# A change to a kernel

A Trainium2 kernel in Tile for eight cores. Each change is traced through the code before it is run; then its result is given, and at the end why.

## The inputs

From the reference program:

~~~python
kernel_name = 'mk_adaln_d1_jaxref_r4_47b42b'
~~~

The reference program's inputs, by name, type and shape, before any split over the cores:

~~~text
L0_attn_input_: bfloat16 [4, 512, 512]
L0_attn_in_proj_w: bfloat16 [3136, 512]
L0_attn_conv1d_weight: bfloat16 [2048, 1, 4]
L0_attn_conv1d_bias: bfloat16 [2048]
L0_attn_z_bias: bfloat16 [1024]
L0_attn_D: bfloat16 [64]
L0_attn_out_proj_w: bfloat16 [512, 1024]
L0_ffn_weight: bfloat16 [512, 512]
L0_ffn_bias: bfloat16 [512]
L0_c: bfloat16 [4, 512]
L0_wmod: bfloat16 [512, 3072]
~~~

## The kernel

This version passes the check below.

~~~python
import numpy as np
import ml_dtypes
import concourse.bass as bass
import concourse.tile as tile
from concourse import mybir
from concourse.libnrt import ArmIdentity
from concourse.kernels.custom_comms.operand import get_peer_info
F32 = mybir.dt.float32
BF = mybir.dt.bfloat16
AF = mybir.ActivationFunctionType
OP = mybir.AluOpType
ET = mybir.EngineType
NARMS = 128
BIG = 1.0e30
def input_shard_spec():
    ab = ("core_a", "core_b")
    return {
        "L0_attn_input_": (ab, None, None),
        "L0_c": (ab, None),
    }
I32 = mybir.dt.int32
def _consts():
    bf = ml_dtypes.bfloat16
    i = np.arange(128)
    same = (i[:, None] // 64) == (i[None, :] // 64)
    tri = ((i[:, None] <= i[None, :]) & same).astype(np.float32)
    striu = ((i[:, None] > i[None, :]) & same).astype(np.float32)
    ind = np.zeros((128, 2, 128), np.float32)
    ind[:64, 0, :] = 1.0
    ind[64:, 1, :] = 1.0
    f32c = np.concatenate([tri, striu, ind.reshape(128, 256)], axis=1)
    ohe = np.zeros((64, 4, 128), np.float32)
    for g in range(4):
        for m in range(128):
            ohe[(m // 16) * 4 + g, g, m] = -1.0
            ohe[32 + (m // 16) * 4 + g, g, m] = -1.0
    roh = np.zeros((16, 8, 64), np.float32)
    for r in range(16):
        roh[r, r % 8, :] = 1.0
    lc = np.zeros((68, 2, 64), np.float32)
    for k in range(64):
        lc[k, :, k + 1:] = 0.0
        for z in range(64):
            if z > k:
                lc[k, :, z] = -BIG
    for cp in range(2):
        for hl in range(2):
            lc[64 + cp * 2 + hl, cp, :] = -1.0
    return f32c, ohe.reshape(64, 512).astype(bf), roh.reshape(16, 512).astype(bf), lc.reshape(68, 128).astype(bf)
def kernel(tc, ins, outs):
    nc = tc.nc
    x_d = ins["L0_attn_input_"]
    w_d = ins["L0_attn_in_proj_w"]
    cw_d = ins["L0_attn_conv1d_weight"]
    cb_d = ins["L0_attn_conv1d_bias"]
    zb_d = ins["L0_attn_z_bias"]
    D_d = ins["L0_attn_D"]
    wo_d = ins["L0_attn_out_proj_w"]
    wf_d = ins["L0_ffn_weight"]
    fb_d = ins["L0_ffn_bias"]
    c_d = ins["L0_c"]
    wm_d = ins["L0_wmod"]
    out_d = outs[0]
    f32c_np, ohe_np, roh_np, lc_np = _consts()
    f32c_d = nc.inline_tensor(f32c_np)
    ohe_d = nc.inline_tensor(ohe_np)
    roh_d = nc.inline_tensor(roh_np)
    lc_d = nc.inline_tensor(lc_np)
    scr = nc.dram_tensor("s_scr", (64, 512), BF)
    par_s = nc.sync.partition_id() % 2
    par_g = nc.gpsimd.partition_id() % 2
    par_p = nc.tensor.partition_id() % 2
    ds = bass.ds
    arms = [ArmIdentity(k, n=NARMS) for k in range(NARMS)]
    by_logical = {a.logical: a for a in arms}
    groups = [list(range(8))]
    def peer(arm, r):
        base = arm.logical - arm.logical % 8
        return get_peer_info(arm.pa, by_logical[base + r].pa)
    from contextlib import ExitStack
    with ExitStack() as es:
        sb = es.enter_context(tc.sbuf_pool(name="sb", bufs=1))
        wk = es.enter_context(tc.sbuf_pool(name="wk", bufs=2))
        ps = es.enter_context(tc.psum_pool(name="ps", bufs=8))
        rg = sb.tile([128, 2, 4, 128], BF, name="rg")
        fin = sb.tile([128, 8, 2, 512], BF, name="fin")
        cc = es.enter_context(tc.collective(replica_groups=groups, shared_outs=[rg[:], fin[:]], sems=4))
        es.enter_context(tc.manual_schedule(engines={ET.PE, ET.Activation, ET.DVE, ET.SP}))
        def pf(name):
            return ps.tile([128, 512], F32, name=name, tag="b")
        def pb(name):
            return ps.tile([128, 1024], BF, name=name, tag="b")
        V, A, G = nc.vector, nc.scalar, nc.gpsimd
        x = sb.tile([128, 4, 512], BF, name="x", tag="m_x")
        x_v = x_d[0].rearrange("(t p) d -> p t d", p=128)
        cT = sb.tile([128, 4], BF, name="cT")
        A.dma_start(out=cT[:], in_=c_d[0].rearrange("(k p) -> p k", p=128))
        nc.sync.dma_start(out=x[:, 0:2], in_=x_v[:, 0:2])
        nc.sync.dma_start(out=x[:, 2:4], in_=x_v[:, 2:4])
        wn = sb.tile([128, 12, 512], BF, name="wn", tag="m_wn")
        wdt = sb.tile([32, 512], BF, name="wdt")
        def wload(dst, base, blocks, step):
            nc.sync.dma_start(
                out=dst,
                in_=w_d[ds(base + par_s * step, blocks * 128), :].rearrange("(b p) d -> p b d", p=128),
            )
        wload(wn[:, 4:6, :], 1024, 2, 256)
        wload(wn[:, 6:8, :], 1536, 2, 256)
        nc.sync.dma_start(out=wdt[:], in_=w_d[ds(3072 + par_s * 32, 32), :])
        wm1 = sb.tile([128, 4, 1024], BF, name="wm1", tag="m_w1")
        wm_v = wm_d.rearrange("(k p) e -> p k e", p=128)
        nc.sync.dma_start(out=wm1[:, 0:2], in_=wm_v[:, 0:2, 0:1024])
        nc.sync.dma_start(out=wm1[:, 2:4], in_=wm_v[:, 2:4, 0:1024])
        wload(wn[:, 0:4, :], 0, 4, 512)
        f32c = sb.tile([128, 512], F32, name="f32c")
        nc.sync.dma_start(out=f32c[:], in_=f32c_d[:, :])
        tri = f32c[:, 0:128]
        striu = f32c[:, 128:256]
        wload(wn[:, 8:12, :], 2048, 4, 512)
        R = sb.tile([84, 16, 512], BF, name="R")
        L = sb.tile([84, 16, 128], BF, name="L")
        nc.sync.dma_start(out=R[68:84], in_=roh_d[:, :].unsqueeze(1).to_broadcast([16, 16, 512]))
        nc.sync.dma_start(out=L[0:68], in_=lc_d[:, :].unsqueeze(1).to_broadcast([68, 16, 128]))
        ohe_t = sb.tile([64, 4, 128], BF, name="ohe")
        nc.sync.dma_start(out=ohe_t[:].rearrange("p g m -> p (g m)"), in_=ohe_d[:, :])
        cw = sb.tile([128, 8, 4], BF, name="cw")
        cbt = sb.tile([128, 8], BF, name="cbt")
        zbt = sb.tile([128, 4], BF, name="zbt")
        ident = sb.tile([128, 128], BF, name="ident")
        G.memset(ident[:], 1.0)
        G.affine_select(out=ident[:], in_=ident[:], pattern=[[-1, 128]], compare_op=OP.is_equal,
                        fill=0.0, base=0, channel_multiplier=1)
        regions = ((4, 2, 1024, 256), (6, 2, 1536, 256), (0, 4, 0, 512))
        for (o, n, base, step) in regions:
            G.dma_start(out=cw[:, o:o + n, :],
                        in_=cw_d[ds(base + par_g * step, n * 128), 0, :].rearrange("(b p) k -> p b k", p=128))
        for (o, n, base, step) in regions:
            G.dma_start(out=cbt[:, o:o + n],
                        in_=cb_d[ds(base + par_g * step, n * 128)].rearrange("(b p) -> p b", p=128))
        G.dma_start(out=zbt[:], in_=zb_d[ds(par_g * 512, 512)].rearrange("(b p) -> p b", p=128))
        Db = sb.tile([128, 32], BF, name="Db")
        G.dma_start(out=Db[:], in_=D_d[ds(par_g * 32, 32)].partition_broadcast(128))
        fbt = sb.tile([128, 4], BF, name="fbt")
        G.dma_start(out=fbt[:], in_=fb_d[:].rearrange("(b p) -> p b", p=128))
        raw = sb.tile([128, 8, 515], BF, name="raw")
        G.memset(raw[:, :, 0:3], 0.0)
        dg = sb.tile([128, 32, 128], BF, name="dg")
        for (o, n) in ((4, 4), (0, 4)):
            G.affine_select(
                out=dg[:, o * 4:(o + n) * 4, :],
                in_=cw[:, o:o + n, :].rearrange("p b k -> p (b k)").unsqueeze(2).to_broadcast([128, n * 4, 128]),
                pattern=[[0, n * 4], [-1, 128]], compare_op=OP.is_equal, fill=0.0, base=0,
                channel_multiplier=1,
            )
        cbf = sb.tile([128, 8], F32, name="cbf")
        G.tensor_copy(out=cbf[:], in_=cbt[:])
        zbf = sb.tile([128, 4], F32, name="zbf")
        G.tensor_copy(out=zbf[:], in_=zbt[:])
        Xp = sb.tile([128, 4, 16, 64], BF, name="Xp")
        G.memset(Xp[:], 0.0)
        won = sb.tile([128, 2, 4, 512], BF, name="won")
        wo_v = wo_d.rearrange("(b p) e -> p b e", p=128)
        nc.sync.dma_start(out=won[:, 0], in_=wo_v[:, :, ds(par_s * 512, 512)])
        nc.sync.dma_start(out=won[:, 1], in_=wo_v[:, :, ds((1 - par_s) * 512, 512)])
        wm2 = sb.tile([128, 4, 2048], BF, name="wm2")
        nc.sync.dma_start(out=wm2[:], in_=wm_v[:, :, 1024:3072])
        wfn = sb.tile([128, 4, 512], BF, name="wfn")
        nc.sync.dma_start(out=wfn[:], in_=wf_d.rearrange("(b p) e -> p b e", p=128))
        xm = sb.tile([128, 2, 512], BF, name="xm")
        for r in range(2):
            nc.sync.dma_start(out=xm[:, r, :], in_=x_d[0, ds(r * 256 + par_s * 128, 128), :])
        scT = sb.tile([128, 4], BF, name="scT")
        A.activation(out=scT[:], in_=cT[:], func=AF.Silu)
        V.tensor_copy(out=R[0:64].rearrange("k a (h s) -> k (a h) s", s=64),
                      in_=ident[0:64, 0:64].unsqueeze(1).to_broadcast([64, 128, 64]))
        def rsqrt(var, n, nm):
            v = sb.tile([128, n], F32, name="rv" + nm)
            y = sb.tile([128, n], F32, name="ry" + nm)
            t = sb.tile([128, n], F32, name="rt" + nm)
            yi = sb.tile([128, n], I32, name="ri" + nm)
            V.tensor_scalar(out=v[:], in0=var, scalar1=1e-5, scalar2=None, op0=OP.add)
            V.tensor_scalar(out=yi[:], in0=v[:].bitcast(I32), scalar1=1, scalar2=None, op0=OP.arith_shift_right)
            V.tensor_scalar(out=yi[:], in0=yi[:], scalar1=-1.0, scalar2=float(0x5F3759DF), op0=OP.mult, op1=OP.add)
            g = yi[:].bitcast(F32)
            for it in range(2):
                V.tensor_tensor(out=t[:], in0=g, in1=g, op=OP.mult)
                V.scalar_tensor_tensor(out=t[:], in0=t[:], scalar=-0.5, in1=v[:], op0=OP.mult, op1=OP.mult)
                V.scalar_tensor_tensor(out=y[:], in0=t[:], scalar=1.5, in1=g, op0=OP.add, op1=OP.mult)
                g = y[:]
            return y
        st1 = sb.tile([128, 4, 6], F32, name="st1")
        mv1 = sb.tile([128, 4, 2], F32, name="mv1")
        for t in range(4):
            V.bn_stats(out=st1[:, t, :], in_=x[:, t, :])
        for t in range(4):
            V.bn_aggr(out=mv1[:, t, :], in_=st1[:, t, :])
        rs1 = rsqrt(mv1[:, :, 1], 4, "a")
        nm1 = sb.tile([128, 4], F32, name="nm1")
        V.scalar_tensor_tensor(out=nm1[:], in0=mv1[:, :, 0], scalar=-1.0, in1=rs1[:], op0=OP.mult, op1=OP.mult)
        xn = sb.tile([128, 4, 512], BF, name="xn", tag="m_xn")
        for t in (0, 1, 2):
            V.tensor_scalar(out=xn[:, t, :], in0=x[:, t, :], scalar1=rs1[:, t:t + 1], scalar2=nm1[:, t:t + 1],
                            op0=OP.mult, op1=OP.add)
        def evac(eng, out, in_):
            if eng is A:
                A.copy(out=out, in_=in_)
            else:
                V.tensor_copy(out=out, in_=in_)
        WT = sb.tile([128, 4, 1536], BF, name="WT")
        wtd = sb.tile([128, 4, 32], BF, name="wtd")
        def wtrans(bp, eng):
            tps = pb("wtps")
            v = tps[:].rearrange("p (b k q) -> p b k q", b=2, k=4)
            for b2 in range(2):
                for k in range(4):
                    nc.tensor.transpose(v[:, b2, k, :], wn[:, bp * 2 + b2, k * 128:(k + 1) * 128], ident[:])
            evac(eng, WT[:, :, bp * 256:(bp + 1) * 256].rearrange("p k (b q) -> p b k q", b=2), v)
        wtrans(2, A)
        wtrans(3, A)
        tpd = pb("wtps")
        vd = tpd[:, 0:128].rearrange("p (k q) -> p k q", k=4)
        for k in range(4):
            nc.tensor.transpose(vd[:, k, :], wdt[:, k * 128:(k + 1) * 128], ident[0:32, 0:32])
        A.copy(out=wtd[:], in_=vd)
        A.activation(out=xn[:, 3, :], in_=x[:, 3, :], func=AF.Identity, scale=rs1[:, 3:4], bias=nm1[:, 3:4])
        hv = []
        for tp in range(2):
            tps = pb("hps")
            v = tps[:].rearrange("p (t k q) -> p t k q", t=2, k=4)
            hv.append(v)
            for t2 in range(2):
                for k in range(4):
                    nc.tensor.transpose(v[:, t2, k, :], xn[:, tp * 2 + t2, k * 128:(k + 1) * 128], ident[:])
        mps = pf("mps")
        for k in range(4):
            for j in range(8):
                nc.tensor.matmul(mps[:, j:j + 1], lhsT=wm1[:, k, j * 128:(j + 1) * 128], rhs=scT[:, k:k + 1],
                                 start=(k == 0 and j == 0), stop=(k == 3), skip_group_check=True)
        mod1 = sb.tile([128, 8], F32, name="mod1")
        V.tensor_copy(out=mod1[:, 0:4], in_=mps[:, 0:4])
        V.tensor_scalar(out=mod1[:, 4:8], in0=mps[:, 4:8], scalar1=1.0, scalar2=None, op0=OP.add)
        hT = sb.tile([128, 4, 512], BF, name="hT", tag="m_h")
        for k in range(4):
            for tp in range(2):
                o = hT[:, k, tp * 256:(tp + 1) * 256].rearrange("p (t q) -> p t q", t=2)
                if tp == 1 and k in (1, 3):
                    A.activation(out=o, in_=hv[tp][:, :, k, :], func=AF.Identity, scale=mod1[:, 4 + k:5 + k],
                                 bias=mod1[:, k:k + 1])
                else:
                    V.tensor_scalar(out=o, in0=hv[tp][:, :, k, :], scalar1=mod1[:, 4 + k:5 + k],
                                    scalar2=mod1[:, k:k + 1], op0=OP.mult, op1=OP.add)
        dps = pf("dps")
        dpv = dps[:, 0:128].rearrange("p (t h) -> p t h", t=4)
        for t in range(4):
            for k in range(4):
                nc.tensor.matmul(dpv[:, t, :], lhsT=hT[:, k, t * 128:(t + 1) * 128], rhs=wtd[:, k, :],
                                 start=(k == 0), stop=(k == 3))
        dt = sb.tile([128, 4, 32], F32, name="dt")
        dtf = dt[:].rearrange("p t h -> p (t h)")
        A.activation(out=dtf, in_=dps[:, 0:128], func=AF.Softplus)
        cv = sb.tile([128, 8, 512], BF, name="cv")
        zs = sb.tile([128, 4, 512], BF, name="zs")
        bs = cv[:, 4:6, :]
        cs = cv[:, 6:8, :]
        def proj(e, eng):
            p1 = pf("p1")
            for k in range(4):
                nc.tensor.matmul(p1[:], lhsT=WT[:, k, e * 128:(e + 1) * 128], rhs=hT[:, k, :], start=(k == 0), stop=(k == 3))
            if e < 8:
                evac(eng, raw[:, e, 3:515], p1[:])
            else:
                A.activation(out=zs[:, e - 8, :], in_=p1[:], func=AF.Silu, bias=zbf[:, e - 8:e - 7])
        def conv(e):
            p2 = pf("p2")
            for k in range(4):
                nc.tensor.matmul(p2[:], lhsT=dg[:, e * 4 + k, :], rhs=raw[:, e, k:k + 512], start=(k == 0), stop=(k == 3))
            A.activation(out=cv[:, e, :], in_=p2[:], func=AF.Silu, bias=cbf[:, e:e + 1])
        dt2 = sb.tile([128, 4, 2, 8, 4], F32, name="dt2")
        ST = sb.tile([64, 512], BF, name="ST")
        dec = sb.tile([128, 2, 4, 2, 8], F32, name="dec")
        decs = sb.tile([128, 4, 32], F32, name="decs")
        rdt = sb.tile([128, 4, 32], F32, name="rdt")
        def cums():
            for a in range(2):
                V.tensor_copy(out=dt2[:, :, a], in_=dt[:].rearrange("p t (g h) -> p t h g", g=4))
            sps = pf("sps")
            for t in range(4):
                nc.tensor.matmul(sps[0:64, t * 128:(t + 1) * 128],
                                 lhsT=dt2[:, t].rearrange("p a h g -> p (a h g)"), rhs=tri, start=True, stop=True)
            V.tensor_copy(out=ST[:], in_=sps[0:64, :])
            V.tensor_tensor(out=ST[32:64, :], in0=sps[32:64, :], in1=ST[32:64, :], op=OP.subtract)
            nc.sync.dma_start(out=scr[:, :], in_=ST[:])
            nc.sync.dma_start(out=L[68:84].rearrange("p a z -> p (a z)"),
                              in_=scr[:, :].rearrange("(a g) t -> a (g t)", g=4))
            for hl in range(2):
                for cp in range(2):
                    row = 64 + cp * 2 + hl
                    nc.sync.dma_start(
                        out=R[row:row + 1, :, :].rearrange("o a (h s) -> o a h s", s=64),
                        in_=bass.AP(tensor=scr, offset=hl * 16384 + cp * 64, ap=[[16384, 1], [128, 16], [2048, 8], [1, 64]]))
        tps_ = []
        def totals():
            tp_ = pf("tot")
            tps_.append(tp_)
            tv = tp_[:, 0:256].rearrange("p (c n) -> p c n", c=2)
            for cp in range(2):
                nc.tensor.matmul(tv[:, cp, :], lhsT=f32c[:, 256 + cp * 128:384 + cp * 128], rhs=dtf, start=True, stop=True)
            nc.tensor.matmul(tp_[:, 256:384], lhsT=striu, rhs=dtf, start=True, stop=True)
            for g2 in range(2):
                for cp in range(2):
                    src = tv[g2 * 64:(g2 + 1) * 64, cp, :].rearrange("p (t a b h) -> p t a b h", t=4, a=2, b=2)
                    A.activation(out=dec[g2 * 64:(g2 + 1) * 64, cp], in_=src[:, :, :, g2, :], func=AF.Exp, scale=-1.0)
            A.activation(out=decs[:].rearrange("p t h -> p (t h)"), in_=tp_[:, 256:384], func=AF.Exp, scale=-1.0)
            V.reciprocal(out=rdt[:], in_=dt[:])
            V.tensor_tensor(out=rdt[:], in0=rdt[:], in1=Db[:].unsqueeze(1).to_broadcast([128, 4, 32]), op=OP.mult)
        EX = sb.tile([128, 3, 4, 512], BF, name="EX", tag="m_wn")
        E = EX[:, 0]
        Xs = EX[:, 1]
        Xd = EX[:, 2]
        Bt = sb.tile([128, 4, 256], BF, name="Bt")
        def xb(t):
            xp = pb("xp")
            for j in range(6):
                nc.tensor.transpose(xp[:, j * 128:(j + 1) * 128], cv[:, j, t * 128:(t + 1) * 128], ident[:])
            xv = xp[:, 0:512].rearrange("p (h q) -> p h q", q=16)
            xq = xp[:, 0:512].rearrange("p (h a q) -> p h a q", a=2, q=16)
            pq = Xp[:, t].rearrange("p h (b q) -> p h b q", q=16)
            A.copy(out=pq[:, :, 0:4:3, :], in_=xq)
            A.copy(out=Bt[:, t, :], in_=xp[:, 512:768])
            V.tensor_tensor(out=Xs[:, t, :].rearrange("p (h q) -> p h q", q=16), in0=xv,
                            in1=decs[:, t, :].unsqueeze(2).to_broadcast([128, 32, 16]), op=OP.mult)
            G.tensor_tensor(out=Xd[:, t, :].rearrange("p (h a q) -> p h a q", a=2, q=16), in0=pq[:, :, 0:4:3, :],
                            in1=rdt[:, t, :].rearrange("p (h a) -> p h a", a=2).unsqueeze(3).to_broadcast([128, 16, 2, 16]),
                            op=OP.mult)
        Gs = sb.tile([128, 4, 4, 64], BF, name="Gs")
        def gmat():
            gp = [pf("gp") for _ in range(2)]
            for t in range(4):
                for cp in range(2):
                    tk = slice(t * 128 + cp * 64, t * 128 + cp * 64 + 64)
                    for a in range(2):
                        for g2 in range(2):
                            o = (t * 2 + a) * 64
                            nc.tensor.matmul(gp[g2][cp * 64:(cp + 1) * 64, o:o + 64],
                                             lhsT=bs[g2 * 64:(g2 + 1) * 64, a, tk], rhs=cs[g2 * 64:(g2 + 1) * 64, a, tk],
                                             start=True, stop=True)
            for g2 in range(2):
                V.tensor_copy(out=Gs[:].rearrange("p t (a b) s -> p t a b s", b=2)[:, :, :, g2, :],
                              in_=gp[g2][:].rearrange("p (t a s) -> p t a s", t=4, a=2))
        proj(4, V)
        proj(5, V)
        conv(4)
        proj(6, V)
        cums()
        conv(5)
        wtrans(0, V)
        proj(7, V)
        totals()
        conv(6)
        wtrans(1, V)
        conv(7)
        proj(0, A)
        proj(1, A)
        conv(0)
        proj(2, A)
        conv(1)
        gmat()
        proj(3, A)
        conv(2)
        wtrans(4, V)
        conv(3)
        wtrans(5, V)
        proj(8, A)
        proj(9, A)
        xb(0)
        proj(10, A)
        xb(1)
        proj(11, A)
        xb(2)
        xb(3)
        def expand():
            for g in range(4):
                ep = pf("ep")
                nc.tensor.matmul(ep[:], lhsT=ohe_t[:, g, :], rhs=ST[:], start=True, stop=True)
                A.activation(out=E[:, g, :], in_=ep[:], func=AF.Exp)
        mod2 = sb.tile([128, 16], F32, name="mod2")
        ab2 = sb.tile([128, 16], F32, name="ab2")
        sg2 = sb.tile([128, 16], F32, name="sg2")
        gfb = sb.tile([128, 4], BF, name="gfb")
        am = sb.tile([128, 4], F32, name="am")
        agb = sb.tile([128, 4], F32, name="agb")
        sg = sb.tile([128, 4, 512], BF, name="sg", tag="m_xn")
        bw = sb.tile([128, 4, 512], BF, name="bw", tag="m_x")
        WoT = sb.tile([128, 8, 512], BF, name="WoT", tag="m_w1")
        bwT = sb.tile([128, 4, 512], BF, name="bwT")
        def mods2():
            mps2 = pf("mps2")
            for k in range(4):
                for j in range(16):
                    nc.tensor.matmul(mps2[:, j:j + 1], lhsT=wm2[:, k, j * 128:(j + 1) * 128], rhs=scT[:, k:k + 1],
                                     start=(k == 0 and j == 0), stop=(k == 3), skip_group_check=True)
            V.tensor_copy(out=mod2[:], in_=mps2[:, 0:16])
            G.tensor_scalar(out=sg2[:], in0=mod2[:], scalar1=0.0, scalar2=2.0, op0=OP.is_ge, op1=OP.mult)
            G.tensor_scalar(out=sg2[:], in0=sg2[:], scalar1=1.0, scalar2=None, op0=OP.subtract)
            G.tensor_tensor(out=ab2[:], in0=mod2[:], in1=sg2[:], op=OP.mult)
            G.tensor_scalar(out=ab2[:], in0=ab2[:], scalar1=0.25, scalar2=None, op0=OP.max)
            G.tensor_tensor(out=ab2[:], in0=ab2[:], in1=sg2[:], op=OP.mult)
            G.tensor_scalar(out=mod2[:, 8:12], in0=mod2[:, 8:12], scalar1=1.0, scalar2=None, op0=OP.add)
            for b in range(4):
                G.tensor_scalar(out=won[:, :, b, :], in0=won[:, :, b, :], scalar1=ab2[:, b:b + 1], scalar2=None, op0=OP.mult)
            G.tensor_tensor(out=gfb[:], in0=ab2[:, 12:16], in1=fbt[:], op=OP.mult)
            G.tensor_scalar(out=sg[:], in0=wfn[:], scalar1=0.0, scalar2=0.5, op0=OP.is_ge, op1=OP.subtract)
            G.tensor_tensor(out=agb[:], in0=am[:], in1=ab2[:, 12:16], op=OP.mult)
            G.tensor_scalar(out=agb[:], in0=agb[:], scalar1=1.0 / 256.0, scalar2=None, op0=OP.mult)
            for b in range(4):
                G.tensor_scalar(out=bw[:, b, :], in0=sg[:, b, :], scalar1=agb[:, b:b + 1], scalar2=None, op0=OP.mult)
        def absmean():
            for b in range(4):
                V.tensor_reduce(out=am[:, b:b + 1], in_=wfn[:, b, :], axis=mybir.AxisListType.X,
                                op=OP.add, apply_absolute_value=True)
        def wo_trans(i, eng):
            tps = pb("wtps")
            v = tps[:].rearrange("p (j q) -> p j q", j=2)
            for j2 in range(2):
                j = i * 2 + j2
                for b in range(4):
                    nc.tensor.transpose(v[:, j2, b * 128:(b + 1) * 128],
                                        won[:, j // 4, b, (j % 4) * 128:(j % 4 + 1) * 128], ident[:])
            evac(eng, WoT[:, i * 2:i * 2 + 2, :], v)
        def bw_trans(i, eng):
            tps = pb("wtps")
            v = tps[:].rearrange("p (j q) -> p j q", j=2)
            for j2 in range(2):
                for b in range(4):
                    nc.tensor.transpose(v[:, j2, b * 128:(b + 1) * 128],
                                        bw[:, b, (i * 2 + j2) * 128:(i * 2 + j2 + 1) * 128], ident[:])
            evac(eng, bwT[:, i * 2:i * 2 + 2, :], v)
        gt = sb.tile([128, 4, 4, 128], BF, name="gt", tag="m_h")
        oc = sb.tile([128, 2, 512], BF, name="oc")
        S = [sb.tile([128, 2, 128], BF, name=f"S{c}") for c in range(8)]
        G.memset(S[0][:], 0.0)
        Ms = {}
        def delta(t):
            M = wk.tile([128, 4, 8, 64], BF, name="M")
            Ms[t] = M
            for g in range(4):
                dl = pf("dl")
                nc.tensor.matmul(dl[:], lhsT=L[:, g * 4 + t, :], rhs=R[:, g * 4 + t, :], start=True, stop=True)
                eL = wk.tile([128, 8, 64], BF, name="eL")
                A.activation(out=eL[:].rearrange("p h s -> p (h s)"), in_=dl[:], func=AF.Exp)
                V.tensor_tensor(out=M[:, g], in0=eL[:],
                                in1=Gs[:, t, g, :].unsqueeze(1).to_broadcast([128, 8, 64]), op=OP.mult)
        def states(t):
            for cp in range(2):
                c = 2 * t + cp
                if c < 7:
                    sp = pf("sp")
                    spv = sp[:, 0:256].rearrange("p (a q) -> p a q", a=2)
                    for g in range(4):
                        g2, a = g % 2, g // 2
                        nc.tensor.matmul(spv[g2 * 64:(g2 + 1) * 64, a, :],
                                         lhsT=Bt[cp * 64:(cp + 1) * 64, t, g * 64:(g + 1) * 64],
                                         rhs=Xs[cp * 64:(cp + 1) * 64, t, g * 128:(g + 1) * 128],
                                         start=True, stop=True)
                    tm = wk.tile([128, 2, 128], F32, name="tm")
                    V.tensor_tensor(
                        out=tm[:].rearrange("p a (h q) -> p (a h) q", q=16),
                        in0=S[c][:].rearrange("p a (h q) -> p (a h) q", q=16),
                        in1=dec[:, cp, t].rearrange("p a h -> p (a h)").unsqueeze(2).to_broadcast([128, 16, 16]),
                        op=OP.mult)
                    V.tensor_tensor(out=S[c + 1][:], in0=tm[:], in1=spv, op=OP.add)
        def outs_(t):
            M = Ms[t]
            yd = [pf("yd") for _ in range(2)]
            for cp in range(2):
                for g in range(4):
                    nc.tensor.matmul(yd[cp][:, g * 64:(g + 1) * 64], lhsT=Xd[:, t, g * 128:(g + 1) * 128],
                                     rhs=ident[:, cp * 64:(cp + 1) * 64], start=(g == 0), stop=False, skip_group_check=True)
            for g in range(4):
                for a in range(2):
                    for j in range(4):
                        h = g * 8 + j * 2 + a
                        for cp in range(2):
                            nc.tensor.matmul(
                                yd[cp][32 * j:32 * j + 32, g * 64:(g + 1) * 64],
                                lhsT=Xp[cp * 64:(cp + 1) * 64, t, h // 2, a * 32:a * 32 + 32],
                                rhs=M[cp * 64:(cp + 1) * 64, g, j * 2 + a, :],
                                start=False, stop=(g == 3 and a == 1), skip_group_check=True)
            yo = [pf("yo") for _ in range(2)]
            for cp in range(2):
                c = 2 * t + cp
                tk = slice(c * 64, c * 64 + 64)
                for g in range(4):
                    g2, a = g % 2, g // 2
                    o = (cp * 2 + a) * 64
                    nc.tensor.matmul(yo[g2][:, o:o + 64], lhsT=S[c][g2 * 64:(g2 + 1) * 64, a, :],
                                     rhs=cs[g2 * 64:(g2 + 1) * 64, a, tk], start=True, stop=True)
            t1 = wk.tile([128, 4, 2, 64], F32, name="t1")
            t2 = wk.tile([128, 4, 128], BF, name="t2")
            for g2 in range(2):
                V.tensor_tensor(
                    out=t1[:].rearrange("p (a b) c s -> p a b c s", b=2)[:, :, g2],
                    in0=yo[g2][:, 0:256].rearrange("p (c a s) -> p a c s", c=2, a=2),
                    in1=E[:, g2::2, t * 128:(t + 1) * 128].rearrange("p a (c s) -> p a c s", c=2),
                    op=OP.mult)
            for cp in range(2):
                V.tensor_tensor(out=t2[:, :, cp * 64:(cp + 1) * 64], in0=t1[:, :, cp, :],
                                in1=yd[cp][:, 0:256].rearrange("p (g s) -> p g s", g=4), op=OP.add)
            V.tensor_tensor(out=gt[:, t], in0=t2[:], in1=zs[:, :, t * 128:(t + 1) * 128], op=OP.mult)
        def exchange(r):
            for arm in tc.SwitchCoreId([ET.Pool], n=NARMS):
                me = arm.logical % 8
                p = peer(arm, me ^ 1)
                cc.remote_dma(rg[:, r], gt[:, 2 * r + 1 - me % 2], remote_sem=cc.sems[r],
                              pid=p.peer_pid, routing_id=p.peer_routing_id, dma_engine_mask=p.peer_dma_mask)
            cc.wait_inc(cc.sems[r], 16, acquire=[rg[:, r]])
        ops = {}
        def outproj(r, part):
            if part == 0:
                ops[r] = pf("op")
                nc.tensor.matmul(ops[r][:], lhsT=ident[:], rhs=xm[:, r, :], start=True, stop=False, skip_group_check=True)
                for j in range(4):
                    nc.tensor.matmul(ops[r][:], lhsT=gt[:, ds(par_p + 2 * r, 1), j, :].rearrange("p a q -> p (a q)"),
                                     rhs=WoT[:, j, :], start=False, stop=False, skip_group_check=True)
            else:
                for j in range(4):
                    nc.tensor.matmul(ops[r][:], lhsT=rg[:, r, j, :], rhs=WoT[:, 4 + j, :], start=False, stop=True,
                                     skip_group_check=True)
        def tail(r):
            op = ops[r]
            st = sb.tile([128, 6], F32, name=f"st2{r}")
            mv = sb.tile([128, 2], F32, name=f"mv2{r}")
            V.bn_stats(out=st[:], in_=op[:])
            V.bn_aggr(out=mv[:], in_=st[:])
            rs = rsqrt(mv[:, 1:2], 1, f"t{r}")
            nm = sb.tile([128, 1], F32, name=f"nm2{r}")
            V.scalar_tensor_tensor(out=nm[:], in0=mv[:, 0:1], scalar=-1.0, in1=rs[:], op0=OP.mult, op1=OP.mult)
            x2 = wk.tile([128, 512], BF, name="x2")
            V.tensor_scalar(out=x2[:, 0:256], in0=op[:, 0:256], scalar1=rs[:], scalar2=nm[:], op0=OP.mult, op1=OP.add)
            A.activation(out=x2[:, 256:512], in_=op[:, 256:512], func=AF.Identity, scale=rs[:], bias=nm[:])
            hp = pb("hp2")
            for k in range(4):
                nc.tensor.transpose(hp[:, k * 128:(k + 1) * 128], x2[:, k * 128:(k + 1) * 128], ident[:])
            h2 = wk.tile([128, 4, 128], BF, name="h2")
            for k in range(4):
                if k < 2:
                    V.tensor_scalar(out=h2[:, k, :], in0=hp[:, k * 128:(k + 1) * 128], scalar1=mod2[:, 8 + k:9 + k],
                                    scalar2=mod2[:, 4 + k:5 + k], op0=OP.mult, op1=OP.add)
                else:
                    A.activation(out=h2[:, k, :], in_=hp[:, k * 128:(k + 1) * 128], func=AF.Identity,
                                 scale=mod2[:, 8 + k:9 + k], bias=mod2[:, 4 + k:5 + k])
            for b in range(4):
                nc.tensor.matmul(op[:, b * 128:(b + 1) * 128], lhsT=gfb[:, b:b + 1].to_broadcast([128, 128]),
                                 rhs=ident[:], start=False, stop=False, skip_group_check=True)
            for k in range(4):
                nc.tensor.matmul(op[:], lhsT=h2[:, k, :], rhs=bwT[:, k, :], start=False, stop=True, skip_group_check=True)
            V.tensor_copy(out=oc[:, r, 0:256], in_=op[:, 0:256])
            A.copy(out=oc[:, r, 256:512], in_=op[:, 256:512])
        out_v = out_d.rearrange("b (r q p) e -> r q p b e", r=2, q=2, p=128)
        def gather(r):
            for arm in tc.SwitchCoreId([ET.Pool, ET.SP], n=NARMS):
                me = arm.logical % 8
                if me == 0:
                    nc.sync.dma_start(out=out_v[r, 0, :, 0, :], in_=oc[:, r, :])
                    cc.wait_inc(cc.sems[2 + r], 80, acquire=[fin[:, :, r, :]])
                    nc.sync.dma_start(out=out_v[r, 1, :, :, :], in_=fin[:, 1::2, r, :])
                    nc.sync.dma_start(out=out_v[r, 0, :, 1:4, :], in_=fin[:, 2::2, r, :])
                else:
                    p = peer(arm, 0)
                    cc.remote_dma(fin[:, me, r, :], oc[:, r, :], remote_sem=cc.sems[2 + r],
                                  pid=p.peer_pid, routing_id=p.peer_routing_id, dma_engine_mask=p.peer_dma_mask)
        expand()
        delta(0)
        states(0)
        absmean()
        mods2()
        delta(1)
        outs_(0)
        states(1)
        delta(2)
        outs_(1)
        exchange(0)
        for i in range(4):
            wo_trans(i, A if i % 2 else V)
        states(2)
        delta(3)
        for i in range(2):
            bw_trans(i, A)
        outs_(2)
        outproj(0, 0)
        outproj(0, 1)
        states(3)
        tail(0)
        outs_(3)
        gather(0)
        exchange(1)
        outproj(1, 0)
        outproj(1, 1)
        tail(1)
        gather(1)
~~~

## The check

Each version is built for the chip and then run in the instruction-level simulator with its race detector on. The run must end, and the outputs must be finite and agree with the reference within bounds. A version can fail by a data race, a semaphore race, a deadlock, NaN or inf, wrong values, a read of memory that it has not written, or a refusal by the build. The simulator fills memory that was never written with NaN and refuses most reads of bytes that still belong to an earlier tile. Tile gives a tile its slot at its first write; tiles of one tag take their slots in the order in which the code first writes them, while other ready work may be reordered; a deadlock over slots is found when the kernel is built.

## Change 1, to the kernel above

~~~diff
--- before.py
+++ after.py
@@ -81,6 +81,7 @@
     with ExitStack() as es:
         sb = es.enter_context(tc.sbuf_pool(name="sb", bufs=1))
         wk = es.enter_context(tc.sbuf_pool(name="wk", bufs=2))
+        ek = es.enter_context(tc.sbuf_pool(name="ek", bufs=4))
         ps = es.enter_context(tc.psum_pool(name="ps", bufs=8))
         rg = sb.tile([128, 2, 4, 128], BF, name="rg")
         fin = sb.tile([128, 8, 2, 512], BF, name="fin")
@@ -104,13 +105,13 @@
                 out=dst,
                 in_=w_d[ds(base + par_s * step, blocks * 128), :].rearrange("(b p) d -> p b d", p=128),
             )
-        wload(wn[:, 4:6, :], 1024, 2, 256)
-        wload(wn[:, 6:8, :], 1536, 2, 256)
-        nc.sync.dma_start(out=wdt[:], in_=w_d[ds(3072 + par_s * 32, 32), :])
         wm1 = sb.tile([128, 4, 1024], BF, name="wm1", tag="m_w1")
         wm_v = wm_d.rearrange("(k p) e -> p k e", p=128)
         nc.sync.dma_start(out=wm1[:, 0:2], in_=wm_v[:, 0:2, 0:1024])
         nc.sync.dma_start(out=wm1[:, 2:4], in_=wm_v[:, 2:4, 0:1024])
+        wload(wn[:, 4:6, :], 1024, 2, 256)
+        nc.sync.dma_start(out=wdt[:], in_=w_d[ds(3072 + par_s * 32, 32), :])
+        wload(wn[:, 6:8, :], 1536, 2, 256)
         wload(wn[:, 0:4, :], 0, 4, 512)
         f32c = sb.tile([128, 512], F32, name="f32c")
         nc.sync.dma_start(out=f32c[:], in_=f32c_d[:, :])
@@ -154,53 +155,52 @@
             )
         cbf = sb.tile([128, 8], F32, name="cbf")
         G.tensor_copy(out=cbf[:], in_=cbt[:])
+        cwf = sb.tile([128, 8, 4], F32, name="cwf")
+        G.tensor_copy(out=cwf[:], in_=cw[:])
+        half = sb.tile([128, 4], F32, name="half")
+        G.memset(half[:], -0.5)
         zbf = sb.tile([128, 4], F32, name="zbf")
         G.tensor_copy(out=zbf[:], in_=zbt[:])
         Xp = sb.tile([128, 4, 16, 64], BF, name="Xp")
         G.memset(Xp[:], 0.0)
+        wfn = sb.tile([128, 4, 512], BF, name="wfn")
+        nc.sync.dma_start(out=wfn[:], in_=wf_d.rearrange("(b p) e -> p b e", p=128))
+        wm2 = sb.tile([128, 4, 2048], BF, name="wm2")
+        nc.sync.dma_start(out=wm2[:], in_=wm_v[:, :, 1024:3072])
         won = sb.tile([128, 2, 4, 512], BF, name="won")
         wo_v = wo_d.rearrange("(b p) e -> p b e", p=128)
         nc.sync.dma_start(out=won[:, 0], in_=wo_v[:, :, ds(par_s * 512, 512)])
         nc.sync.dma_start(out=won[:, 1], in_=wo_v[:, :, ds((1 - par_s) * 512, 512)])
-        wm2 = sb.tile([128, 4, 2048], BF, name="wm2")
-        nc.sync.dma_start(out=wm2[:], in_=wm_v[:, :, 1024:3072])
-        wfn = sb.tile([128, 4, 512], BF, name="wfn")
-        nc.sync.dma_start(out=wfn[:], in_=wf_d.rearrange("(b p) e -> p b e", p=128))
         xm = sb.tile([128, 2, 512], BF, name="xm")
         for r in range(2):
             nc.sync.dma_start(out=xm[:, r, :], in_=x_d[0, ds(r * 256 + par_s * 128, 128), :])
         scT = sb.tile([128, 4], BF, name="scT")
         A.activation(out=scT[:], in_=cT[:], func=AF.Silu)
-        V.tensor_copy(out=R[0:64].rearrange("k a (h s) -> k (a h) s", s=64),
-                      in_=ident[0:64, 0:64].unsqueeze(1).to_broadcast([64, 128, 64]))
-        def rsqrt(var, n, nm):
-            v = sb.tile([128, n], F32, name="rv" + nm)
+        def rsqrt(mv, n, nm):
             y = sb.tile([128, n], F32, name="ry" + nm)
-            t = sb.tile([128, n], F32, name="rt" + nm)
-            yi = sb.tile([128, n], I32, name="ri" + nm)
-            V.tensor_scalar(out=v[:], in0=var, scalar1=1e-5, scalar2=None, op0=OP.add)
-            V.tensor_scalar(out=yi[:], in0=v[:].bitcast(I32), scalar1=1, scalar2=None, op0=OP.arith_shift_right)
-            V.tensor_scalar(out=yi[:], in0=yi[:], scalar1=-1.0, scalar2=float(0x5F3759DF), op0=OP.mult, op1=OP.add)
-            g = yi[:].bitcast(F32)
-            for it in range(2):
-                V.tensor_tensor(out=t[:], in0=g, in1=g, op=OP.mult)
-                V.scalar_tensor_tensor(out=t[:], in0=t[:], scalar=-0.5, in1=v[:], op0=OP.mult, op1=OP.mult)
-                V.scalar_tensor_tensor(out=y[:], in0=t[:], scalar=1.5, in1=g, op0=OP.add, op1=OP.mult)
-                g = y[:]
-            return y
+            m = sb.tile([128, n], F32, name="rm" + nm)
+            G.tensor_scalar(out=y[:], in0=mv[:, :, 1], scalar1=1e-5, scalar2=None, op0=OP.add)
+            G.tensor_tensor(out=y[:], in0=y[:], in1=half[:, 0:n], op=OP.pow)
+            G.tensor_scalar(out=m[:], in0=mv[:, :, 0], scalar1=-1.0, scalar2=None, op0=OP.mult)
+            G.tensor_tensor(out=m[:], in0=m[:], in1=y[:], op=OP.mult)
+            return y, m
+        def warm(n):
+            junk = pf("junk")
+            for _ in range(n):
+                nc.tensor.matmul(junk[:, 0:128], lhsT=ident[:], rhs=ident[:], start=True, stop=True)
         st1 = sb.tile([128, 4, 6], F32, name="st1")
         mv1 = sb.tile([128, 4, 2], F32, name="mv1")
         for t in range(4):
             V.bn_stats(out=st1[:, t, :], in_=x[:, t, :])
         for t in range(4):
             V.bn_aggr(out=mv1[:, t, :], in_=st1[:, t, :])
-        rs1 = rsqrt(mv1[:, :, 1], 4, "a")
-        nm1 = sb.tile([128, 4], F32, name="nm1")
-        V.scalar_tensor_tensor(out=nm1[:], in0=mv1[:, :, 0], scalar=-1.0, in1=rs1[:], op0=OP.mult, op1=OP.mult)
+        rs1, nm1 = rsqrt(mv1, 4, "a")
         xn = sb.tile([128, 4, 512], BF, name="xn", tag="m_xn")
-        for t in (0, 1, 2):
-            V.tensor_scalar(out=xn[:, t, :], in0=x[:, t, :], scalar1=rs1[:, t:t + 1], scalar2=nm1[:, t:t + 1],
-                            op0=OP.mult, op1=OP.add)
+        for t in (0, 1):
+            V.tensor_scalar(out=xn[:, t, :], in0=x[:, t, :], scalar1=mv1[:, t, 0:1], scalar2=rs1[:, t:t + 1],
+                            op0=OP.subtract, op1=OP.mult)
+        for t in (2, 3):
+            A.activation(out=xn[:, t, :], in_=x[:, t, :], func=AF.Identity, scale=rs1[:, t:t + 1], bias=nm1[:, t:t + 1])
         def evac(eng, out, in_):
             if eng is A:
                 A.copy(out=out, in_=in_)
@@ -215,14 +215,13 @@
                 for k in range(4):
                     nc.tensor.transpose(v[:, b2, k, :], wn[:, bp * 2 + b2, k * 128:(k + 1) * 128], ident[:])
             evac(eng, WT[:, :, bp * 256:(bp + 1) * 256].rearrange("p k (b q) -> p b k q", b=2), v)
-        wtrans(2, A)
-        wtrans(3, A)
-        tpd = pb("wtps")
-        vd = tpd[:, 0:128].rearrange("p (k q) -> p k q", k=4)
-        for k in range(4):
-            nc.tensor.transpose(vd[:, k, :], wdt[:, k * 128:(k + 1) * 128], ident[0:32, 0:32])
-        A.copy(out=wtd[:], in_=vd)
-        A.activation(out=xn[:, 3, :], in_=x[:, 3, :], func=AF.Identity, scale=rs1[:, 3:4], bias=nm1[:, 3:4])
+        def wdt_trans():
+            tpd = pb("wtps")
+            vd = tpd[:, 0:128].rearrange("p (k q) -> p k q", k=4)
+            for k in range(4):
+                nc.tensor.transpose(vd[:, k, :], wdt[:, k * 128:(k + 1) * 128], ident[0:32, 0:32])
+            A.copy(out=wtd[:], in_=vd)
+        warm(48)
         hv = []
         for tp in range(2):
             tps = pb("hps")
@@ -231,6 +230,7 @@
             for t2 in range(2):
                 for k in range(4):
                     nc.tensor.transpose(v[:, t2, k, :], xn[:, tp * 2 + t2, k * 128:(k + 1) * 128], ident[:])
+        warm(12)
         mps = pf("mps")
         for k in range(4):
             for j in range(8):
@@ -243,12 +243,15 @@
         for k in range(4):
             for tp in range(2):
                 o = hT[:, k, tp * 256:(tp + 1) * 256].rearrange("p (t q) -> p t q", t=2)
-                if tp == 1 and k in (1, 3):
+                if tp == 1 and k < 3:
                     A.activation(out=o, in_=hv[tp][:, :, k, :], func=AF.Identity, scale=mod1[:, 4 + k:5 + k],
                                  bias=mod1[:, k:k + 1])
                 else:
                     V.tensor_scalar(out=o, in0=hv[tp][:, :, k, :], scalar1=mod1[:, 4 + k:5 + k],
                                     scalar2=mod1[:, k:k + 1], op0=OP.mult, op1=OP.add)
+        wtrans(2, V)
+        wdt_trans()
+        wtrans(3, A)
         dps = pf("dps")
         dpv = dps[:, 0:128].rearrange("p (t h) -> p t h", t=4)
         for t in range(4):
@@ -258,19 +261,31 @@
         dt = sb.tile([128, 4, 32], F32, name="dt")
         dtf = dt[:].rearrange("p t h -> p (t h)")
         A.activation(out=dtf, in_=dps[:, 0:128], func=AF.Softplus)
+        VCONV = (5, 7, 1, 3)
+        vacc = {}
         cv = sb.tile([128, 8, 512], BF, name="cv")
         zs = sb.tile([128, 4, 512], BF, name="zs")
         bs = cv[:, 4:6, :]
         cs = cv[:, 6:8, :]
-        def proj(e, eng):
+        def proj(e):
             p1 = pf("p1")
             for k in range(4):
                 nc.tensor.matmul(p1[:], lhsT=WT[:, k, e * 128:(e + 1) * 128], rhs=hT[:, k, :], start=(k == 0), stop=(k == 3))
-            if e < 8:
-                evac(eng, raw[:, e, 3:515], p1[:])
+            if e >= 8:
+                A.activation(out=zs[:, e - 8, :], in_=p1[:], func=AF.Silu, bias=zbf[:, e - 8:e - 7])
+            elif e in VCONV:
+                acc = wk.tile([128, 512], F32, name="acc")
+                A.activation(out=acc[:], in_=p1[:], func=AF.Identity, scale=cwf[:, e, 3:4], bias=cbf[:, e:e + 1])
+                for d in (1, 2, 3):
+                    V.scalar_tensor_tensor(out=acc[:, d:512], in0=p1[:, 0:512 - d], scalar=cwf[:, e, 3 - d:4 - d],
+                                           in1=acc[:, d:512], op0=OP.mult, op1=OP.add)
+                vacc[e] = acc
             else:
-                A.activation(out=zs[:, e - 8, :], in_=p1[:], func=AF.Silu, bias=zbf[:, e - 8:e - 7])
+                A.copy(out=raw[:, e, 3:515], in_=p1[:])
         def conv(e):
+            if e in VCONV:
+                A.activation(out=cv[:, e, :], in_=vacc[e][:], func=AF.Silu)
+                return
             p2 = pf("p2")
             for k in range(4):
                 nc.tensor.matmul(p2[:], lhsT=dg[:, e * 4 + k, :], rhs=raw[:, e, k:k + 512], start=(k == 0), stop=(k == 3))
@@ -347,37 +362,6 @@
             for g2 in range(2):
                 V.tensor_copy(out=Gs[:].rearrange("p t (a b) s -> p t a b s", b=2)[:, :, :, g2, :],
                               in_=gp[g2][:].rearrange("p (t a s) -> p t a s", t=4, a=2))
-        proj(4, V)
-        proj(5, V)
-        conv(4)
-        proj(6, V)
-        cums()
-        conv(5)
-        wtrans(0, V)
-        proj(7, V)
-        totals()
-        conv(6)
-        wtrans(1, V)
-        conv(7)
-        proj(0, A)
-        proj(1, A)
-        conv(0)
-        proj(2, A)
-        conv(1)
-        gmat()
-        proj(3, A)
-        conv(2)
-        wtrans(4, V)
-        conv(3)
-        wtrans(5, V)
-        proj(8, A)
-        proj(9, A)
-        xb(0)
-        proj(10, A)
-        xb(1)
-        proj(11, A)
-        xb(2)
-        xb(3)
         def expand():
             for g in range(4):
                 ep = pf("ep")
@@ -406,18 +390,19 @@
             G.tensor_scalar(out=ab2[:], in0=ab2[:], scalar1=0.25, scalar2=None, op0=OP.max)
             G.tensor_tensor(out=ab2[:], in0=ab2[:], in1=sg2[:], op=OP.mult)
             G.tensor_scalar(out=mod2[:, 8:12], in0=mod2[:, 8:12], scalar1=1.0, scalar2=None, op0=OP.add)
-            for b in range(4):
-                G.tensor_scalar(out=won[:, :, b, :], in0=won[:, :, b, :], scalar1=ab2[:, b:b + 1], scalar2=None, op0=OP.mult)
             G.tensor_tensor(out=gfb[:], in0=ab2[:, 12:16], in1=fbt[:], op=OP.mult)
-            G.tensor_scalar(out=sg[:], in0=wfn[:], scalar1=0.0, scalar2=0.5, op0=OP.is_ge, op1=OP.subtract)
             G.tensor_tensor(out=agb[:], in0=am[:], in1=ab2[:, 12:16], op=OP.mult)
             G.tensor_scalar(out=agb[:], in0=agb[:], scalar1=1.0 / 256.0, scalar2=None, op0=OP.mult)
+        def wscale():
             for b in range(4):
-                G.tensor_scalar(out=bw[:, b, :], in0=sg[:, b, :], scalar1=agb[:, b:b + 1], scalar2=None, op0=OP.mult)
+                V.tensor_scalar(out=won[:, :, b, :], in0=won[:, :, b, :], scalar1=ab2[:, b:b + 1], scalar2=None, op0=OP.mult)
+            for b in range(4):
+                V.tensor_scalar(out=bw[:, b, :], in0=sg[:, b, :], scalar1=agb[:, b:b + 1], scalar2=None, op0=OP.mult)
         def absmean():
             for b in range(4):
                 V.tensor_reduce(out=am[:, b:b + 1], in_=wfn[:, b, :], axis=mybir.AxisListType.X,
                                 op=OP.add, apply_absolute_value=True)
+            V.tensor_scalar(out=sg[:], in0=wfn[:], scalar1=0.0, scalar2=0.5, op0=OP.is_ge, op1=OP.subtract)
         def wo_trans(i, eng):
             tps = pb("wtps")
             v = tps[:].rearrange("p (j q) -> p j q", j=2)
@@ -446,9 +431,9 @@
             for g in range(4):
                 dl = pf("dl")
                 nc.tensor.matmul(dl[:], lhsT=L[:, g * 4 + t, :], rhs=R[:, g * 4 + t, :], start=True, stop=True)
-                eL = wk.tile([128, 8, 64], BF, name="eL")
+                eL = ek.tile([128, 8, 64], BF, name="eL")
                 A.activation(out=eL[:].rearrange("p h s -> p (h s)"), in_=dl[:], func=AF.Exp)
-                V.tensor_tensor(out=M[:, g], in0=eL[:],
+                (G if g == 1 else V).tensor_tensor(out=M[:, g], in0=eL[:],
                                 in1=Gs[:, t, g, :].unsqueeze(1).to_broadcast([128, 8, 64]), op=OP.mult)
         def states(t):
             for cp in range(2):
@@ -532,11 +517,9 @@
             mv = sb.tile([128, 2], F32, name=f"mv2{r}")
             V.bn_stats(out=st[:], in_=op[:])
             V.bn_aggr(out=mv[:], in_=st[:])
-            rs = rsqrt(mv[:, 1:2], 1, f"t{r}")
-            nm = sb.tile([128, 1], F32, name=f"nm2{r}")
-            V.scalar_tensor_tensor(out=nm[:], in0=mv[:, 0:1], scalar=-1.0, in1=rs[:], op0=OP.mult, op1=OP.mult)
+            rs, nm = rsqrt(mv[:].unsqueeze(1), 1, f"t{r}")
             x2 = wk.tile([128, 512], BF, name="x2")
-            V.tensor_scalar(out=x2[:, 0:256], in0=op[:, 0:256], scalar1=rs[:], scalar2=nm[:], op0=OP.mult, op1=OP.add)
+            V.tensor_scalar(out=x2[:, 0:256], in0=op[:, 0:256], scalar1=mv[:, 0:1], scalar2=rs[:], op0=OP.subtract, op1=OP.mult)
             A.activation(out=x2[:, 256:512], in_=op[:, 256:512], func=AF.Identity, scale=rs[:], bias=nm[:])
             hp = pb("hp2")
             for k in range(4):
@@ -569,32 +552,66 @@
                     p = peer(arm, 0)
                     cc.remote_dma(fin[:, me, r, :], oc[:, r, :], remote_sem=cc.sems[2 + r],
                                   pid=p.peer_pid, routing_id=p.peer_routing_id, dma_engine_mask=p.peer_dma_mask)
+        proj(4)
+        proj(5)
+        totals()
+        proj(6)
+        cums()
+        conv(4)
+        wtrans(0, V)
+        proj(7)
+        conv(5)
+        conv(6)
+        V.tensor_copy(out=R[0:64].rearrange("k a (h s) -> k (a h) s", s=64),
+                      in_=ident[0:64, 0:64].unsqueeze(1).to_broadcast([64, 128, 64]))
+        proj(0)
+        proj(1)
+        conv(7)
+        conv(0)
+        wtrans(1, V)
+        proj(2)
+        proj(3)
+        conv(1)
+        gmat()
+        conv(2)
+        wtrans(4, A)
+        wtrans(5, V)
+        proj(8)
+        conv(3)
+        proj(9)
+        absmean()
+        xb(0)
+        proj(10)
+        xb(1)
+        proj(11)
+        xb(2)
+        xb(3)
+        mods2()
         expand()
         delta(0)
         states(0)
-        absmean()
-        mods2()
         delta(1)
+        states(1)
         outs_(0)
-        states(1)
         delta(2)
+        wscale()
         outs_(1)
         exchange(0)
+        states(2)
+        states(3)
+        delta(3)
+        outs_(2)
+        outs_(3)
+        exchange(1)
         for i in range(4):
-            wo_trans(i, A if i % 2 else V)
-        states(2)
-        delta(3)
+            wo_trans(i, A)
         for i in range(2):
             bw_trans(i, A)
-        outs_(2)
         outproj(0, 0)
         outproj(0, 1)
-        states(3)
+        outproj(1, 0)
         tail(0)
-        outs_(3)
         gather(0)
-        exchange(1)
-        outproj(1, 0)
         outproj(1, 1)
         tail(1)
         gather(1)
~~~

### Trace

1. The hunks, in order.
 - A new pool `ek` (bufs=4) is added.
 - The loads of `wm1`, `wn[:, 4:8]` and `wdt` change order on SP.
 - New tiles `cwf` [128,8,4] and `half` [128,4] appear. The loads of `wfn`, `wm2` and `won` change order, and the `R[0:64]` copy moves later.
 - `rsqrt` becomes four Pool instructions with `OP.pow`. `warm(n)` adds matmuls into a PSUM tile `junk`, tag "b". `xn` tile 2 goes to ScalarE, where tile 3 already was.
 - The `wdt` transposes become `wdt_trans`. `wtrans(2)`, `wtrans(3)` and it run after `hT`.
 - `proj`/`conv` for e in `(5, 7, 1, 3)` use a VectorE path with `acc` (pool `wk`, bufs=2).
 - `wscale` is split from `mods2`, and `sg` moves into `absmean`, both on VectorE.
 - `eL` moves to `ek`, and `M[:, 1]` goes to Pool.
 - `tail` uses the new `rsqrt`.
 - The call sequence at the end is rewritten.

2. Space. The large tiles of `sb`, with shared tags counted once, come to about 174,600 bytes per partition (`fin` 16384, `R` 16384, `wm2` 16384, `wn`/`EX` 12288, `WT` 12288 and so on). `wk` without `eL` is M 4096 + tm 1024 + t1 2048 + t2, x2, h2 at 1024 each = 10240, doubled to 20480. `acc` adds 2 × 2048 = 4096 and `ek` is 4 × 1024 = 4096. Small padded tiles are near 1500. The total is about 204,800 against about 208 KiB, so some 8 KB stays free and the kernel fits.

3. `rsqrt` shapes. For `mv1` [128,4,2], `mv[:, :, 1]` is [128,4], matching `y` and `half[:, 0:4]`. In `tail`, `mv[:].unsqueeze(1)` is [128,1,2], so `[:, :, 1]` is [128,1] and `half[:, 0:1]` matches. `half` is written by `G.memset(half[:], -0.5)` before any read. The values are y = (var+1e-5)^-0.5 and m = -mean·y. All operands are F32 in SBUF, so Pool touches no PSUM.

4. Is `OP.pow` legal on Pool in `tensor_tensor`? The Trainium skill does not say which ALU operations Pool accepts. The printed form has two F32 tensor inputs of equal shape and no shape or memory fault. The base is positive, var + 1e-5, so the power gives no NaN. This remains the one operand that no line proves.

5. Normalisation. `(x - mv1[:, t, 0:1]) * rs1` equals x·rs + nm. Both pointer scalars are F32, as the Trainium skill's scalar-operand rule requires (two in one instruction share a dtype). Tiles 2 and 3 use scale `rs1` and bias `nm1`, the same function. In `tail`, in0 is PSUM and the scalars are SBUF, which leaves one PSUM tensor input. The values agree.

6. `warm`. Does an unread `junk` hold a bank? Its only accessors are PE matmuls, so its release follows the last of them. `ident` is written by Pool, and Tile orders that. Each matmul has `start=True` and covers `[:, 0:128]`; repeated writes by one engine follow PE order. `junk` sits in its own bank, so the bit clearing that the Trainium skill describes for PSUM cannot reach `hv` or `mps`. Harmless.

7. Weight transposes versus projections. `wtrans(2)` fills e=4,5 and `wtrans(3)` fills 6,7, both before `proj(4)`. `wtrans(0)` precedes `proj(0)`/`proj(1)`, `wtrans(1)` precedes `proj(2)`/`proj(3)`, and `wtrans(4)` and `wtrans(5)` precede `proj(8)`. `wdt_trans` precedes the `dps` matmuls that read `wtd`. No read is early.

8. The VectorE convolution. The old output is out[t] = Σ cw[k]·raw[t+k] with raw[j+3] = p1[j], so tap k reads p1[t-(3-k)]. The new code starts with tap 3 plus the bias, then for d=1 adds `p1[:, 0:511]·cw[2]` into `acc[:, 1:512]`, for d=2 cw[1], for d=3 `p1[:, 0:509]·cw[0]` into `acc[:, 3:512]`. The first d columns get nothing, as the zero padding gave. `conv` then applies Silu with no bias, since the bias is already in. Input and output overlap exactly (`acc[:, d:512]` both times), and only `p1` is in PSUM. The values are equal, with less rounding.

9. `acc` slots. `proj(5)` takes the first and `proj(7)` the second, then `conv(5)` reads the first. `proj(1)` needs a slot: `conv(5)` stands before it. `conv(7)` comes next, and `proj(3)` needs a slot: `conv(7)` stands before it. Then `conv(1)` and `conv(3)` read the right tiles through `vacc[e]`. No cycle.

10. Unwritten `raw`. For e in VCONV, `raw[:, e, 3:515]` is never written. Its only reader, the `p2` matmul, is skipped by the `return`. For e = 4, 6, 0, 2 `A.copy` writes it. Closed.

11. Convolutions before consumers. `gmat` reads cv 4–7, and `conv(4)`, `conv(5)`, `conv(6)`, `conv(7)` all precede it. `xb(0)` reads cv 0–5, and `conv(3)` precedes it. `totals` runs before `cums`; it reads `dtf`, `f32c` and `Db`, none produced by `cums`. `xb` reads `decs` and `rdt`, already produced. `R[0:64]` is copied before `delta(0)`, and the DMA rows 64–67 and 68–83 are disjoint from it.

12. Shared tags. `EX` (m_wn) is first written in `xb(0)`, after `wtrans(5)`, the last reader of `wn`. `sg` (m_xn) follows the `hv` transposes. `bw` (m_x) follows the reads of `x`. `WoT` (m_w1) follows `mps`. `gt` (m_h) is first written in `outs_(0)`, after `proj(11)`. All are ordered.

13. `mods2`, `absmean`, `wscale`. `absmean` writes `am` and `sg`; `mods2` then forms `agb` and `ab2`; `wscale` scales `won` and writes `bw`; `wo_trans` and `bw_trans` follow. VectorE waits for Pool in `wscale`, and the Pool work there needs only earlier VectorE work (`mod2`, `am`). No circle.

14. `M` slots. `delta(0)` and `delta(1)` take both; `outs_(0)` frees one before `delta(2)`, and `outs_(1)` frees the other before `delta(3)`. Pool writes `M[:, 1]` while VectorE writes other g slices. `eL` and `Gs` are SBUF, so Pool is legal here. `outs_` reads `M` by PE, and Tile waits on both writers.

15. `states(2)` and `states(3)` now precede `outs_(2)`. Each `S[c]` is its own tile, so `S[4]` to `S[7]` keep their values. c=7 is skipped and `S[7]` comes from c=6.

16. PSUM. `outs_` holds two `yd` and two `yo`. At the end `ops[0]`, `ops[1]` and one `hp2` are live, three of eight. ScalarE now reads `hv[1]` for k=0,1,2 and VectorE k=3: one bank, two engines, which the Trainium skill lists as a collision if simultaneous. Tile serialises two engines on one bank. The same covers `p1`, where the VectorE taps also need `acc` from ScalarE. `pf` banks are never needed by a writer before their program-earlier readers, so no slot cycle appears.

17. Cross-core order. Now exchange(0), exchange(1), gather(0), gather(1). `exchange(1)` needs the peer's `outs_(3)`, which needs its Pool work in `delta(3)`, which can be held by exchange(0); that sends only what `outs_(0)` or `outs_(1)` wrote. Core 0's gather wait needs others' `tail(0)` and their exchange(1), whose send from core 0 precedes its gather. The new Pool `rsqrt` in `tail(1)` may sit behind gather(0), but no remote send of gather(0) needs it. `sems[0..3]` keep one use each. The constant 80 is unchanged and so are its senders and masks. No deadlock or semaphore race.

18. Weighing. No trace reached a fault. The riskiest new access is the Pool `OP.pow`, with operands made safe by `G.memset(half[:], -0.5)` and the `1e-5` add; its acceptance by the build is the residual doubt, ahead of any Pool ordering stall. The forecast is that the version passes.

Verdict before the run: it passes the check (chance of passing: 80 in 100).

### Result

The version passed the check.

## Why change 1 passed

A near version read memory that it had not written, or went out of bounds:

~~~text
concourse.bass_interp.WorkerFailure: Worker process crashed during simulation: 1 (exit code 1), 2 (exit code 1), 3 (exit code 1), 4 (exit code 1), 5 (exit code 1), 6 (exit code 1), 7 (exit code 1), 8 (exit code 1)
Worker 1 raised RuntimeError: Attempt to read data for sbuf tensor am_660 (id: 63) accessed memory that's uninitialized
(The other workers' errors are in this exception's `raised`, and on stderr.)
~~~

From that version to this one:

~~~diff
--- before.py
+++ after.py
@@ -363,37 +363,4 @@
                 V.tensor_copy(out=Gs[:].rearrange("p t (a b) s -> p t a b s", b=2)[:, :, :, g2, :],
                               in_=gp[g2][:].rearrange("p (t a s) -> p t a s", t=4, a=2))
-        proj(4)
-        proj(5)
-        totals()
-        proj(6)
-        cums()
-        conv(4)
-        wtrans(0, V)
-        proj(7)
-        conv(5)
-        conv(6)
-        V.tensor_copy(out=R[0:64].rearrange("k a (h s) -> k (a h) s", s=64),
-                      in_=ident[0:64, 0:64].unsqueeze(1).to_broadcast([64, 128, 64]))
-        proj(0)
-        proj(1)
-        conv(7)
-        conv(0)
-        wtrans(1, V)
-        proj(2)
-        proj(3)
-        conv(1)
-        gmat()
-        conv(2)
-        wtrans(4, A)
-        wtrans(5, V)
-        proj(8)
-        conv(3)
-        proj(9)
-        xb(0)
-        proj(10)
-        xb(1)
-        proj(11)
-        xb(2)
-        xb(3)
         def expand():
             for g in range(4):
@@ -586,8 +553,41 @@
                     cc.remote_dma(fin[:, me, r, :], oc[:, r, :], remote_sem=cc.sems[2 + r],
                                   pid=p.peer_pid, routing_id=p.peer_routing_id, dma_engine_mask=p.peer_dma_mask)
+        proj(4)
+        proj(5)
+        totals()
+        proj(6)
+        cums()
+        conv(4)
+        wtrans(0, V)
+        proj(7)
+        conv(5)
+        conv(6)
+        V.tensor_copy(out=R[0:64].rearrange("k a (h s) -> k (a h) s", s=64),
+                      in_=ident[0:64, 0:64].unsqueeze(1).to_broadcast([64, 128, 64]))
+        proj(0)
+        proj(1)
+        conv(7)
+        conv(0)
+        wtrans(1, V)
+        proj(2)
+        proj(3)
+        conv(1)
+        gmat()
+        conv(2)
+        wtrans(4, A)
+        wtrans(5, V)
+        proj(8)
+        conv(3)
+        proj(9)
+        absmean()
+        xb(0)
+        proj(10)
+        xb(1)
+        proj(11)
+        xb(2)
+        xb(3)
         mods2()
         expand()
         delta(0)
-        absmean()
         states(0)
         delta(1)
~~~

The place where the near version broke is the order of the calls `absmean()` and `mods2()`, which were two functions already before the change. `mods2` runs `G.tensor_tensor(out=agb[:], in0=am[:], in1=ab2[:, 12:16], op=OP.mult)`, and the only writer of `am` is the `V.tensor_reduce(out=am[:, b:b + 1], ...)` loop in `absmean`.

Tile derives dependencies from the order in which the code accesses a tile, so a read written before the first write has no producer to wait for. The version keeps this right with the call `absmean()` between `proj(9)` and `xb(0)`, ahead of `mods2()`.

The near version ran `mods2()`, `expand()`, `delta(0)` and only then `absmean()`. Its message names `am_660` as uninitialized SBUF, which is that Pool read of `am`. Its diff moves `absmean()` up before `mods2()`; the projection block also moves down past the later definitions, because `absmean` is a function defined after the block's former place.

The same call also writes `sg`, which `wscale` reads; in the near version that write still preceded `wscale()`, since its diff leaves every line after `delta(1)` as it is here. The new Pool `OP.pow` was accepted by the build and gave values within bounds.

The trace in hindsight. The forecast was right. Step 13 decided it: `absmean` writes `am`, then `mods2` forms `agb`, though it did not quote the two calls in order.

Step 12's "`gt` (m_h) is first written in `outs_(0)`, after `proj(11)`" holds in the new sequence. Step 14's "`outs_(0)` frees one before `delta(2)`" holds in the new sequence. In step 2, `wk` without `eL` recounts to 4096 + 1024 + 2048 + 3 × 1024 = 10240, doubled 20480, as written.

Step 4 left Pool `OP.pow` open and step 18 rested on it; the result settles that the checker accepts it, not what a chip does. Step 17 is inexact: by `gt[:, 2 * r + 1 - me % 2]` only an even core sends the `outs_(3)` part of `gt` in `exchange(1)`, and an odd core sends the `outs_(2)` part; its conclusion is unchanged. No step's conclusion is false.

To carry over. When a Tile kernel's helper calls are reordered, check for each tile that the helper writing it is called before the helper reading it, since Tile adds no wait for a write that the code places after the read.
